# A change to a kernel

A Trainium2 kernel in raw Bass. Each change is traced through the code before it is run; then its result is given, and at the end why.

## The inputs

From the reference program:

~~~python
kernel_name = 'mk_sandwich_d1_jaxref_r8_baf5f8'
~~~

The reference program's inputs, by name, type and shape:

~~~text
L0_attn_x: float32 [4, 1024, 128]
L0_attn_w_qkv: float32 [384, 128]
L0_attn_w_out: float32 [128, 128]
L0_attn_sorf_signs: float32 [16, 4, 3, 64]
L0_attn_sorf_scales: float32 [16, 4, 64]
L0_ffn_gate_w: float32 [8, 128]
L0_ffn_gate_b: float32 [8]
L0_ffn_w1: float32 [8, 128, 512]
L0_ffn_b1: float32 [8, 512]
L0_ffn_w2: float32 [8, 512, 128]
L0_ffn_b2: float32 [8, 128]
~~~

## The kernel

This version passes the check below. Parts that the changes do not touch are left out, as marked.

~~~python
from contextlib import ExitStack
import numpy as np
import concourse.bass as bass
from concourse import mybir
F32 = mybir.dt.float32
F16 = mybir.dt.float16
I32 = mybir.dt.int32
U32 = mybir.dt.uint32
ALU = mybir.AluOpType
ACT = mybir.ActivationFunctionType
AX = mybir.AxisListType
P = 128
NC, L, E = 4, 1024, 128
NT = L // P
CH = 4
NH, D, M = 16, 8, 32
HG = P // M
NG = NH // HG
W = HG * (D + 1)
SP_ = 64
HALF = D // 2
GH = HG * HALF
SLOTS = 4
NX, HID = 8, 512
HC = HID // P
N = NC * L
TT = N // P
NB = (2 * N + NX * (P - 1)) // P
LN_EPS = 1e-5
DEN_EPS = 1e-6
CHUNKS = TT // CH
UN = 8
HB = 4
HOT = 4
ROUNDS = -(-(NB + 2) // UN)
def bc(ap, axis, n):
    shape = list(ap.shape)
    shape.insert(axis, n)
    return ap.unsqueeze(axis).to_broadcast(shape)
def sandwich_kernel(nc, x, wqk, wv, wo, sgn1, sgn2, sgn3, scl, gate_w, gate_b, w1, b1, w2, b2,
# ... lines 41 to 43 left out
    xn_d = nc.dram_tensor("xn_rows", (N, E), F32, kind="Internal").ap()
    y_d = nc.dram_tensor("y_rows", (2 * N + UN * P, E), F32, kind="Internal").ap()
    xn_v = xn_d.rearrange("(t p) e -> p t e", p=P)
    y_v = y_d[0:2 * N, :].rearrange("(t p) e -> p t e", p=P)
    with ExitStack() as ctx:
        def sb(name, shape, dt=F32):
            return ctx.enter_context(nc.sbuf_tensor(name, shape, dt))
        def sem(name):
            return ctx.enter_context(nc.semaphore(name))
        bank = [ctx.enter_context(nc.psum_tensor(f"bank{i}", [P, 512], F32)) for i in range(8)]
        T_BANK, V_BANK, Z_BANK, S_BANK = bank[0], bank[1], bank[2], bank[3]
        QK_BANK, PHI_BANK = bank[4:6], bank[6:8]
        RT_BANK = V_BANK, QK_BANK[0], V_BANK, QK_BANK[1]
        LAST_BANK = PHI_BANK[0]
# ... lines 58 to 104 left out
        x2T = sb("x2T", [P, 2, 512])
        w1_sb, w2_sb = sb("w1_sb", [P, NX, HID]), sb("w2_sb", [P, NX, HC, E])
        w1c = sb("w1c", [P, 2, HID])
        b1_sb, b1_all = sb("b1_sb", [64, P]), sb("b1_all", [P, P], F16)
        b1_h = sb("b1_h", [64, P], F16)
# ... lines 110 to 138 left out
        eb3, ebf, ebp = sb("eb3", [1, NB, NX]), sb("ebf", [1, NB]), sb("ebp", [1, UN * (ROUNDS + 1)])
        words_f, words_i = sb("words_f", [1, 2, ROUNDS + 1]), sb("words_i", [1, ROUNDS + 1], I32)
        next_i = sb("next_i", [1, ROUNDS], I32)
        ix = sb("ix", [P, 6, NB])
        idx = sb("idx", [P, 2, NB], U32)
        gat_i, sca_i = sb("gat_i", [P, UN], U32), sb("sca_i", [P, UN], U32)
        taken = [0]
        def carve(a, b, dt=F32):
            words = a * b * (1 if dt == F32 else 2) // (1 if dt == F32 else 4)
            flat = qphi[:, :, :].rearrange("p g l -> p (g l)")[:, taken[0]:taken[0] + words]
            taken[0] += words
            return (flat if dt == F32 else flat.bitcast(dt)).rearrange("p (a b) -> p a b", a=a)
        xg, xgT = carve(UN, E), carve(2, E)
        hid, y_sb = carve(2, HID), carve(UN, E)
        XG_BANK, H_BANK, Y_BANK = bank[0:2], bank[4:6], bank[6:8]
        IDX_BANK, RANK_BANK, TOTAL_BANK = bank[2], bank[4], bank[5]
# ... lines 155 to 157 left out
        s = {k: sem(k) for k in (
            "route_const", "sm_sub", "sm_exp", "masks", "ranked", "hot_ready", "hot_part", "hot_tile", "hot_used", "sel_ready", "bias_ready", "idx_done",
            "idx_ready", "eb_ready", "gi_ready", "si_ready", "xg_done", "xg_copied", "w1_ready", "h_done", "hid_ready",
            "y_done", "y_ready", "u_done", "f_var", "f_rstd", "f_norm",
            "o_ready", *(f"{k}_land{i}" for k in "gs" for i in range(UN)),
            "y_ld0", "y_ld1", "carried", "f_bias", "o_st",
# ... lines 164 to 172 left out
        S = type("Sems", (), s)
        block = ctx.enter_context(nc.Block())
        def drive(step):
            step(-1, False, False, True)
            step(0, False, True, True)
            return step
        @block.sync
        def _(sp):
# ... lines 181 to 197 left out
            for half in range(2):
                sp.dma_start(b2_sb[32 * half:32 * half + NX, :], b2).then_inc(S.ld_b, 16)
            sp.dma_start(w1_sb[:, :, :], w1.rearrange("x p f -> p x f")).then_inc(S.ld_w, 16)
            sp.dma_start(w2_sb[:, :, :, :], w2.rearrange("x (c p) o -> p x c o", p=P)).then_inc(S.ld_w, 16)
            def store(c, h):
                sp.wait_ge(S.xn2_ready, 2 * c + h + 1)
                sp.dma_start(xn_v[:, bass.ds(NT * c + CH * h, CH), :], xn2[:, h, :, :])\
                    .then_inc(S.xn_st1 if h else S.xn_st0, 16)
            def step(c, prev, cur, nxt):
                if prev:
                    store(c - 1, 0)
                    store(c - 1, 1)
# ... lines 210 to 216 left out
            def load(k, q):
                for half, dst in enumerate((y1, y2)):
                    sp.dma_start(dst[:, bass.ds(CH * k, CH), :], y_v[:, bass.ds(TT * half + CH * k, CH), :])\
                        .then_inc(S.y_ld1 if q else S.y_ld0, 16)
            load(0, 0)
# ... lines 222 to 226 left out
            with sp.Fori(0, CHUNKS) as k:
                sp.wait_ge(S.o_ready, k + 1)
                sp.dma_start(out_d[:, bass.ds(CH * k, CH), :], y2[:, bass.ds(CH * k, CH), :]).then_inc(S.o_st, 16)
            sp.wait_ge(S.o_st, 16 * CHUNKS)
        @block.gpsimd
        def _(pool):
            own = [0]
            def settle(ins):
                ins.then_inc(S.pool_own, 1)
                own[0] += 1
                pool.wait_ge(S.pool_own, own[0])
# ... lines 238 to 260 left out
            def selectors():
                pool.memset(sel2[:, :, :], 0.0)
                settle(pool.memset(sel1[:, :, :, :], 0.0))
                for half in range(2):
                    settle(pool.affine_select(out=sel1[:, :, :, :], in_=sel1[:, :, :, :], compare_op=ALU.not_equal,
                                              fill=1.0, base=-32 * half, channel_multiplier=1,
                                              pattern=[[-HC, NX], [-1, HC], [0, P]]))
                    ins = pool.affine_select(out=sel2[:, :, :], in_=sel2[:, :, :], compare_op=ALU.not_equal,
                                             fill=1.0, base=-32 * half, channel_multiplier=1,
                                             pattern=[[-1, NX], [0, P]])
                    settle(ins)
                pool.tensor_copy(carrier[0:1, 1:2], mhalf[0:1, 0:1]).then_inc(S.sel_ready, 1)
            def power(src, dst, h, have, value, done):
                pool.wait_ge(have, value)
                pool.tensor_tensor(dst[:, h, :], src[:, h, :], mhalf[:, :], ALU.pow).then_inc(done, 1)
            def add_rotated(c, p):
                pool.wait_ge(S.rope_read, 4 * c + p + 1)
                if p >= 2 or not (isinstance(c, int) and c == 0):
                    pool.wait_ge(S.rl_ready, 4 * c + p - 1)
                for h in range(2):
# ... lines 281 to 288 left out
            def rot_low(c, p):
                pool.wait_ge(S.rh_ready, 4 * c + p + 1)
                parts = rot4[:, 2 * p:2 * p + 2, :, :, :, :].rearrange("p t a g s x -> p (t a g) s x")
                pool.tensor_tensor(parts[:, :, 1, :], rot[:, p % 2, :].rearrange("p (b x) -> p b x", x=2 * GH),
                                   parts[:, :, 0, :], ALU.subtract).then_inc(S.rl_ready, 1)
            def add_x(c, h):
                pool.wait_ge(S.z_read, 2 * c + h + 1)
                pool.tensor_tensor(x2_sb[:, bass.ds(NT * c + CH * h, CH), :],
                                   x_sb[:, bass.ds(NT * c + CH * h, CH), :], z_sb[:, h, :, :],
                                   ALU.add).then_inc(S.x2_ready, 1)
            def scale_v(c, h):
                pool.wait_ge(S.e_ready, 2 * c + h + 1)
                pool.wait_ge(S.v_copied, 2 * c + h + 1)
                ts = slice(CH * h, CH * h + CH)
                pool.tensor_tensor(
                    vext[:, ts, :].rearrange("p t (h d) -> p (t h) d", d=D + 1)[:, :, 0:D],
                    v_sb[:, ts, :].rearrange("p t (h d) -> p (t h) d", d=D),
                    bc(ek[:, ts, :].rearrange("p t h -> p (t h)"), 2, D),
                    ALU.mult).then_inc(S.vext_ready, 1)
            def step(c, prev, cur, nxt):
                if prev:
                    power(zvp, zr, 0, S.z_var, 2 * c - 1, S.z_rstd)
                if nxt:
                    for h in range(2):
                        power(vpe, rstd, h, S.ln1_var, 2 * c + 3 + h, S.ln1_rstd)
                if isinstance(c, int) and c == 0:
                    route_constants()
                if prev:
# ... lines 317 to 352 left out
            def hot_tiles(m, q):
                pool.wait_ge(S.hot_ready, m + 1)
                at = slice(HOT * m, HOT * m + HOT) if isinstance(m, int) else bass.ds(HOT * m, HOT)
                pool.tensor_tensor(hot_b[:, q, :, 1, :], hot_a[:, q, :, :], bc(jtab[:, at], 2, NB), ALU.mult)\
                    .then_inc(S.hot_tile, 1)
            selectors()
# ... lines 359 to 361 left out
            def block_step(n, i):
                if i % 2:
                    return
                fixed = isinstance(n, int)
                gathers = [j for j in range(2) if not fixed or n + j < NB]
                scatters = [j for j in range(2) if not fixed or LAG <= n + j < NB + LAG]
                if gathers:
                    pool.wait_ge(S.gi_ready, n + gathers[-1] + 1)
                if scatters:
                    pool.wait_ge(S.y_ready, n + scatters[-1] - LAG + 1)
                if not (fixed and n == 0):
                    pool.wait_ge(S.carried, n)
                pool.tensor_tensor(carrier[0:1, 1:2], mhalf[0:1, 0:1], mhalf[0:1, 0:1], ALU.add)\
                    .then_inc(S.carried, 2)
                for j in gathers:
                    pool.indirect_dma_start(
                        out=xg[:, i + j, :], out_offset=None, in_=xn_d,
                        in_offset=bass.IndirectOffsetOnAxis(ap=gat_i[:, i + j:i + j + 1], axis=0))\
                        .then_inc(s[f"g_land{i + j}"], 16)
                for j in scatters:
                    k = (i + j - LAG) % UN
                    pool.indirect_dma_start(
                        out=y_d, out_offset=bass.IndirectOffsetOnAxis(ap=sca_i[:, k:k + 1], axis=0),
                        in_=y_sb[:, k, :], in_offset=None).then_inc(s[f"s_land{k}"], 16)
            rounds(pool, block_step, NB + LAG, 2 * UN)
            def power_f(k, q):
                pool.wait_ge(S.f_var, k + 1)
                pool.tensor_tensor(zr[:, q, :], zvp[:, q, :], mhalf[:, :], ALU.pow).then_inc(S.f_rstd, 1)
                pool.wait_ge(S.f_rstd, k + 1)
                pool.tensor_tensor(zb[:, q, :], zm[:, q, :], zr[:, q, :], ALU.mult).then_inc(S.f_bias, 1)
            def add_x2(k):
                pool.wait_ge(S.f_norm, k + 1)
                ts = bass.ds(CH * k, CH)
                pool.tensor_tensor(y2[:, ts, :], x2_sb[:, ts, :], y1[:, ts, :], ALU.add).then_inc(S.o_ready, 1)
            power_f(0, 0)
# ... lines 397 to 404 left out
        def _(act):
            def copy(src, dst, have, value, done):
                act.wait_ge(have, value)
                act.activation(dst, src, ACT.Copy).then_inc(done, 1)
            def features_k(c, t):
                act.wait_ge(S.pk_done, NT * c + t + 1)
                act.activation(kphi[:, t, :], PHI_BANK[t % 2][:, :], ACT.Exp).then_inc(S.ek_done, 1)
            def features_q(c, j):
                act.wait_ge(S.pq_done, 2 * NG * c + j + 1)
                h, g = j // NG, j % NG
                act.activation(qphi[:, g, 512 * h:512 * h + 512], PHI_BANK[j % 2][:, :],
                               ACT.Exp).then_inc(S.eq_done, 1)
            def square(c, p):
                act.wait_ge(S.rot_ready, 4 * c + p + 1)
                if p >= 2:
                    act.wait_ge(S.nrm_ready, 4 * c + p - 1)
                else:
                    if not (isinstance(c, int) and c == 0):
                        act.wait_ge(S.nrm_ready, 4 * c + p - 1)
                act.activation(sq[:, p % 2, :], rot[:, p % 2, :], ACT.Square).then_inc(S.sq_done, 1)
            def rot_high(c, p):
                act.wait_ge(S.rot_ready, 4 * c + p + 1)
                act.activation(rot4[:, 2 * p:2 * p + 2, :, :, 0:SLOTS:2, :].rearrange("p t a g s x -> p (t a g) s x"),
                               bc(rot[:, p % 2, :].rearrange("p (b x) -> p b x", x=2 * GH), 2, 2), ACT.Copy)\
                    .then_inc(S.rh_ready, 1)
            def factors(c, h):
                act.wait_ge(S.nrm_ready, 4 * c + 2 * h + 2)
                ts = slice(CH * h, CH * h + CH)
                act.activation(eq_all[:, bass.ds(NT * c + CH * h, CH), :], nrm[:, ts, 0, :], ACT.Exp, scale=-0.5)
                act.activation(vext[:, ts, :].rearrange("p t (h d) -> p t h d", d=D + 1)[:, :, :, D],
                               nrm[:, ts, 1, :], ACT.Exp, scale=-0.5)
                act.activation(ek[:, ts, :], nrm[:, ts, 1, :], ACT.Exp, scale=-0.5).then_inc(S.e_ready, 1)
            def copy_rot(c, p, q):
                act.wait_ge(S.rt_done, 8 * c + 4 * q + p + 1)
                act.activation((qT if q else kT)[:, :, 2 * P * p:2 * P * p + 2 * P],
                               RT_BANK[p][:, :].bitcast(F16).rearrange("p (g t) -> p g t", g=NG), ACT.Copy)\
                    .then_inc(S.rt_copied, 1)
            def copy_v(c, h):
                copy(V_BANK[:, :], v_sb[:, CH * h:CH * h + CH, :].rearrange("p t f -> p (t f)"),
                     S.v_done, 2 * c + h + 1, S.v_copied)
# ... lines 445 to 513 left out
            def hot_parts(m, q):
                act.wait_ge(S.hot_ready, m + 1)
                act.activation(hot_b[:, q, :, 0, :], hot_a[:, q, :, :], ACT.Copy, scale=part1[:, 0:1])\
                    .then_inc(S.hot_part, 1)
            act.wait_ge(S.route_const, 1)
            hot_groups(act, hot_parts)
            def block_step(n, i):
                if not (isinstance(n, int) and (n < 1 or n > NB)):
                    act.wait_ge(S.h_done, n)
                    act.activation(hid[:, (i - 1) % 2, :], H_BANK[(i - 1) % 2][:, :], ACT.Relu)\
                        .then_inc(S.hid_ready, 1)
                if isinstance(n, int) and n == 5:
                    act.wait_ge(S.sm_sub, 1)
                    act.activation(expo, prob, ACT.Exp).then_inc(S.sm_exp, 1)
            rounds(act, block_step, NB + 2, UN)
            def weigh(k, q):
                act.wait_ge(S.y_ld1 if q else S.y_ld0, 16 * (k - q) + 32)
                for t in range(CH):
                    at = bass.ds(CH * k + t, 1)
                    ins = act.activation(tile(y1, at), tile(y1, at), ACT.Copy, scale=gates[:, 0, at])
                ins.then_inc(S.u_done, 1)
            def normalise(k, q):
                act.wait_ge(S.f_bias, k + 1)
                for t in range(CH):
                    at = bass.ds(CH * k + t, 1)
                    ins = act.activation(tile(y1, at), tile(y2, at), ACT.Identity, scale=zr[:, q, t:t + 1],
                                         bias=zb[:, q, t:t + 1])
                ins.then_inc(S.f_norm, 1)
# ... lines 542 to 550 left out
        def _(pe):
            pe.wait_ge(S.pool_const, 1)
            def transposes(dst, tiles, done):
                for i, src in enumerate(tiles):
                    ins = pe.transpose(dst[:, P * i:P * i + P], src, ident[:, :])
                ins.then_inc(done, 1)
            def x_transposes(c, h):
                pe.wait_ge(S.xn_ready, 2 * c + h + 1)
                transposes(T_BANK if h else V_BANK, [xn[:, CH * h + t, :] for t in range(CH)], S.xt_done)
            def project(c, p):
                pe.wait_ge(S.xt_copied, 2 * c + p // 2 + 1)
                if p >= 2 or not (isinstance(c, int) and c == 0):
                    pe.wait_ge(S.rope_read, 4 * c + p - 1)
                for t in (2 * p, 2 * p + 1):
                    ins = pe.matmul(QK_BANK[p % 2][:, 2 * E * (t % 2):2 * E * (t % 2 + 1)],
                                    xT[:, P * t:P * t + P], wqk_sb[:, :], start=True, stop=True)
                ins.then_inc(S.qk_done, 1)
            def project_v(c, h):
                if h:
                    pe.wait_ge(S.v_copied, 2 * c + 1)
                for t in range(CH):
                    ins = pe.matmul(V_BANK[:, E * t:E * t + E], xT[:, P * (CH * h + t):P * (CH * h + t) + P],
                                    wv_sb[:, :], start=True, stop=True)
                ins.then_inc(S.v_done, 1)
            def rot_transposes(c, p, q):
                dst = RT_BANK[p][:, :].bitcast(F16)
                for g in range(NG):
                    for t in range(2):
                        at = 2 * P * g + P * t
                        ins = pe.transpose(dst[:, at:at + P],
                                           rot4[:, 2 * p + t, 1 - q, g, :, :].rearrange("p s x -> p (s x)"),
                                           ident16[:, :])
                ins.then_inc(S.rt_done, 1)
            def phi_k(c, t):
                for g in range(NG):
                    ins = pe.matmul(PHI_BANK[t % 2][:, P * g:P * g + P], kT[:, g, P * t:P * t + P], sorf[:, g, :],
                                    start=True, stop=True, skip_group_check=True)
                ins.then_inc(S.pk_done, 1)
            def sums(c, t):
                pe.wait_ge(S.ek_done, NT * c + t + 1)
                if t % CH == 0:
                    pe.wait_ge(S.vext_ready, 2 * c + t // CH + 1)
                if t == 0 and not (isinstance(c, int) and c == 0):
                    pe.wait_ge(S.s_ready, c)
                    if not (isinstance(c, int) and c == 1):
                        pe.wait_ge(S.lg_read, 2 * c - 2)
                for g in range(NG):
# ... lines 598 to 602 left out
            def phi_q(c, j):
                if j < 2:
                    pe.wait_ge(S.ek_done, NT * c + NT - 1 + j)
                else:
                    pe.wait_ge(S.eq_done, 2 * NG * c + j - 1)
                h, g = j // NG, j % NG
                pe.matmul(PHI_BANK[j % 2][:, :], sorf[:, g, :], qT[:, g, 512 * h:512 * h + 512],
                          start=True, stop=True).then_inc(S.pq_done, 1)
# ... lines 611 to 624 left out
            def att_transposes(c, h):
                pe.wait_ge(S.nu_read, 4 * c + 2 * h + 2)
                transposes(T_BANK, [att[:, CH * h + t, :] for t in range(CH)], S.at_done)
            def out_project(c, h, dst=Z_BANK):
                pe.wait_ge(S.at_copied, 2 * c + h + 1)
                for t in range(CH):
                    ins = pe.matmul(dst[:, E * t:E * t + E], attT[:, h, P * t:P * t + P], wo_sb[:, :],
                                    start=True, stop=True)
                ins.then_inc(S.z_done, 1)
            def second_transform():
                pe.wait_ge(S.u_ready, 1)
                pe.matmul(PHI_BANK[0][0:SP_, 0:P], had_sb[:, :], u2[:, :], start=True, stop=True)\
                    .then_inc(S.t2_done, 1)
            def third_transform():
                pe.wait_ge(S.u_ready, 2)
                for g in range(NG):
                    ins = pe.matmul(PHI_BANK[1][:, M * g:M * g + M],
                                    u3[:, g, :, :, :].rearrange("p s h x -> p (s h x)"),
                                    had_sb[:, 0:M], start=True, stop=True, skip_group_check=True)
                ins.then_inc(S.t3_done, 1)
            def x2_transposes(c, h):
                pe.wait_ge(S.xn2_ready, 2 * c + h + 1)
                transposes(T_BANK, [xn2[:, h, t, :] for t in range(CH)], S.x2t_done)
            def logits(c, h):
                pe.wait_ge(S.x2t_copied, 2 * c + h + 1)
                for t in range(CH):
                    ins = pe.matmul((S_BANK if h else Z_BANK)[:, NX * t:NX * t + NX], x2T[:, h, P * t:P * t + P], gw_sb[:, :],
                                    start=True, stop=True)
                ins.then_inc(S.lg_done, 1)
            def step(c, prev, cur, nxt):
                for t in range(NT):
# ... lines 656 to 678 left out
                    if nxt and t == 5:
# ... lines 680 to 682 left out
                        x_transposes(c + 1, 1)
                        if not cur:
                            second_transform()
                            pe.wait_ge(S.ld_proj, 32)
# ... lines 687 to 692 left out
                        if j == 0:
                            pe.wait_ge(S.rt_copied, 8 * c + 8)
                        phi_q(c, j)
                        if j < 2:
                            sums(c, NT - 2 + j)
                    if nxt and j == 0:
                        project_v(c + 1, 0)
                    if prev and j == 0:
                        if nxt:
                            pe.wait_ge(S.xt_copied, 2 * c + 4)
                        x2_transposes(c - 1, 0)
                    if nxt and j == 2:
                        project(c + 1, 2)
                    if prev and j == 3:
                        pe.wait_ge(S.z_read, 2 * c if cur else 2 * c - 1)
                        logits(c - 1, 0)
                    if nxt and j == 4:
                        project(c + 1, 3)
                        project_v(c + 1, 1)
                if cur:
                    outputs(c, 0)
                    outputs(c, 1)
                if prev:
                    pe.wait_ge(S.x2t_copied, 2 * c - 1)
                    x2_transposes(c - 1, 1)
                if nxt:
                    pe.wait_ge(S.rl_ready, 4 * c + 5)
                    pe.wait_ge(S.v_copied, 2 * c + 4)
                    rot_transposes(c + 1, 0, 0)
                if cur:
                    outputs(c, 2)
                if nxt:
                    pe.wait_ge(S.rope_read, 4 * c + 7)
                    pe.wait_ge(S.rl_ready, 4 * c + 6)
                    rot_transposes(c + 1, 1, 0)
                    if not cur:
                        third_transform()
                if cur:
                    outputs(c, 3)
                    if prev:
                        pe.wait_ge(S.x2t_copied, 2 * c)
                    att_transposes(c, 0)
                if nxt:
                    pe.wait_ge(S.rt_copied, 8 * c + 9)
                    pe.wait_ge(S.rl_ready, 4 * c + 7)
                    rot_transposes(c + 1, 2, 0)
                if prev:
                    logits(c - 1, 1)
                if cur:
                    if prev:
                        pe.wait_ge(S.lg_read, 2 * c - 1)
                    else:
                        pe.wait_ge(S.ld_gate, 64)
                    out_project(c, 0)
                if nxt:
                    pe.wait_ge(S.rope_read, 4 * c + 8)
                    pe.wait_ge(S.rl_ready, 4 * c + 8)
                    rot_transposes(c + 1, 3, 0)
            step(-1, False, False, True)
            pe.wait_ge(S.sorf_ready, 1)
            step(0, False, True, True)
            with pe.Fori(1, NC - 1) as c:
                step(c, True, True, True)
            step(NC - 1, True, True, False)
            step(NC, True, False, False)
            pe.wait_ge(S.masks, 1)
            pe.wait_ge(S.route_const, 1)
            pe.matmul(RANK_BANK[:, 0:TT * NX], tri16[:, :], mask16[:, :], start=True, stop=True)
            pe.matmul(TOTAL_BANK[:, 0:TT * NX], ones16[:, :], mask16[:, :], start=True, stop=True).then_inc(S.ranked, 1)
            def place(m, q):
                pe.wait_ge(S.hot_part, m + 1)
                pe.wait_ge(S.hot_tile, m + 1)
                for i in range(HOT):
                    ins = pe.matmul(IDX_BANK[:, 0:2 * NB], hot_r[:, q, i, :],
                                    hot_b[:, q, i, :, :].rearrange("p c b -> p (c b)"),
                                    start=(isinstance(m, int) and m + i == 0), stop=False, skip_group_check=True)
                ins.then_inc(S.hot_used, 1)
            hot_groups(pe, place)
            def gather_transposes(b, i):
                q = i % 2
                pe.wait_ge(s[f"g_land{i}"], landed(b, i))
                pe.transpose(XG_BANK[q][:, 0:E], xg[:, i, :], ident[:, :]).then_inc(S.xg_done, 1)
            def hidden(b, q, e):
                pe.wait_ge(S.xg_copied, b + 1)
                pe.wait_ge(S.w1_ready, b + 1)
                pe.matmul(H_BANK[q][:, :], b1_all[:, :],
                          sel1[:, bass.ds(e, 1), :, :].rearrange("p o c t -> p (o c t)"),
                          start=True, stop=False, skip_group_check=True)
                for c in range(HC):
                    dst = H_BANK[q][:, P * c:P * c + P]
                    ins = pe.matmul(dst, w1c[:, q, P * c:P * c + P],
                                    xgT[:, q, :], start=False, stop=True, skip_group_check=True)
                ins.then_inc(S.h_done, 1)
            def output(b, q, e, between):
                pe.wait_ge(S.hid_ready, b + 1)
                dst = Y_BANK[q]
                for c in range(HC):
                    pe.matmul(dst[:, 0:E], hid[:, q, P * c:P * c + P],
                              w2_sb[:, bass.ds(e, 1), c, :].rearrange("p o f -> p (o f)"),
                              start=(c == 0), stop=False, skip_group_check=True)
                    if c == 0:
                        between()
                pe.matmul(dst[:, 0:E], sel2[:, bass.ds(e, 1), :].rearrange("p o t -> p (o t)"), b2_all[:, :],
                          start=False, stop=True, skip_group_check=True).then_inc(S.y_done, 1)
            pe.wait_ge(S.eb_ready, 1)
            pe.wait_ge(S.sel_ready, 1)
            pe.wait_ge(S.bias_ready, 1)
            pe.wait_ge(S.ld_w, 32)
            expert_of, word = {}, []
            def unpack(k):
                if k <= UN:
                    expert_of[k - 2] = pe.snap((word[0] >> (3 * k)) & (NX - 1))
            def block_step(n, i):
                if not (isinstance(n, int) and n >= NB):
                    gather_transposes(n, i)
                if not (isinstance(n, int) and (n < 1 or n > NB)):
                    hidden(n - 1, (i - 1) % 2, expert_of[i - 1])
                if not (isinstance(n, int) and n < 2):
                    output(n - 2, i % 2, expert_of[i - 2], lambda: unpack(i + 2))
                else:
                    unpack(i + 2)
            def expert_round(n, count):
                at = slice(n // UN, n // UN + 1) if isinstance(n, int) else bass.ds(n // UN, 1)
                _, word[:] = nc.values_load_multi_w_load_instructions(
                    words_i[0:1, at], engines=(pe.engine,), min_val=0, max_val=NX ** (UN + 1) - 1)
                for k in range(2):
                    unpack(k)
            rounds(pe, block_step, NB + 2, UN, expert_round)
        @block.vector
        def _(dve):
            done = [0]
            base = [0]
            def mark(ins):
                ins.then_inc(S.dve_done, 1)
                done[0] += 1
            def settle():
                dve.wait_ge(S.dve_done, base[0] + done[0])
            def statistics(tiles, st, m, v, h, ready, minus_mean=None):
                for t, src in enumerate(tiles):
                    ins = dve.bn_stats(st[:, h, t, :], src)
                mark(ins)
                settle()
                if minus_mean is None:
                    dve.tensor_copy(carrier[:, 0:1], mhalf[:, 0:1])
                for t in range(CH):
                    ins = dve.bn_aggr(m[:, h, t, :], st[:, h, t, :])
                mark(ins)
                settle()
                if minus_mean is not None:
                    dve.tensor_scalar(minus_mean[:, h, :], m[:, h, :, 0], -1.0, None, ALU.mult)
                dve.tensor_scalar(v[:, h, :], m[:, h, :, 1], LN_EPS, None, ALU.add).then_inc(ready, 1)
            def normalise(dst, src, m, r, h, finished):
                for t in range(CH):
                    ins = dve.tensor_scalar(dst[t], src[t], m[:, h, t, 0:1], r[:, h, t:t + 1],
                                            ALU.subtract, ALU.mult)
                ins.then_inc(finished, 1)
            def x_tiles(c, h):
                return [x_sb[:, bass.ds(NT * c + CH * h + t, 1), :].rearrange("p o e -> p (o e)")
                        for t in range(CH)]
            def rope(c, p):
                dve.wait_ge(S.qk_done, 4 * c + p + 1)
                if p >= 2:
                    dve.wait_ge(S.rot_ready, 4 * c + p - 1)
                elif not (isinstance(c, int) and c == 0):
                    dve.wait_ge(S.rot_ready, 4 * c + p - 1)
                qk = QK_BANK[p % 2]
                dve.tensor_tensor(rc[:, p % 2, :].rearrange("p (t r i) -> p t r i", t=2, i=HALF),
                                  qk[:, :].rearrange("p (t r i) -> p t r i", t=2, i=HALF),
                                  bc(cos_sb[:, 2 * p:2 * p + 2, :], 2, 2 * E // HALF), ALU.mult)
                for h in range(2):
                    dst, src = (b.rearrange("p (t a h f) -> p t a h f", t=2, a=2, h=2)[:, :, :, k]
                                for b, k in ((rs_[:, p % 2, :], h), (qk[:, :], 1 - h)))
                    ins = dve.tensor_tensor(dst, src, bc(sin_sb[:, 2 * p:2 * p + 2, h, :], 2, 2), ALU.mult)
                ins.then_inc(S.rope_read, 1)
            def squares(c, p):
                dve.wait_ge(S.sq_done, 4 * c + p + 1)
                dve.tensor_reduce(
                    nrm[:, 2 * p:2 * p + 2, :, :].rearrange("p t a (g h) -> p (t a g) h", g=NG),
                    sq[:, p % 2, :].rearrange("p (b s h i) -> p b h s i", s=2, h=HG, i=HALF),
                    AX.XY, ALU.add).then_inc(S.nrm_ready, 1)
            def mask_sums(c):
                dve.wait_ge(S.s_done, c + 1)
                dve.tensor_tensor(s_sb[:, :].rearrange("p (g w) -> p g w", g=NG)[:, :, 0:W],
                                  S_BANK[:, 0:NG * W].rearrange("p (g w) -> p g w", g=NG),
                                  bc(sm_sb[:, :], 1, NG), ALU.mult).then_inc(S.s_ready, 1)
            def divide(c, n):
                dve.wait_ge(S.nu_done, 4 * c + n + 1)
                nu = PHI_BANK[n % 2][:, 0:2 * NG * W].rearrange("p (t h d) -> p t h d", t=2, d=D + 1)
                eqs = eq_all[:, bass.ds(NT * c + 2 * n, 2), :]
                d0, d1, d2, d3 = (den[:, n % 2, k, :, :] for k in range(4))
                mark(dve.scalar_tensor_tensor(out=d0, in0=nu[:, :, :, D], scalar=1.0 / M, in1=eqs,
                                              op0=ALU.mult, op1=ALU.mult))
                settle()
                mark(dve.tensor_scalar(d1, d0, DEN_EPS, None, ALU.max))
                settle()
                mark(dve.reciprocal(d2, d1))
                settle()
                mark(dve.scalar_tensor_tensor(out=d3, in0=d2, scalar=1.0 / M, in1=eqs,
                                              op0=ALU.mult, op1=ALU.mult))
                settle()
                dve.tensor_tensor(
                    att[:, 2 * n:2 * n + 2, :].rearrange("p t (h d) -> p (t h) d", d=D),
                    nu.rearrange("p t h d -> p (t h) d")[:, :, 0:D],
                    bc(d3.rearrange("p t h -> p (t h)"), 2, D), ALU.mult).then_inc(S.nu_read, 1)
            def z_statistics(c, h, src=Z_BANK):
                dve.wait_ge(S.z_done, 2 * c + h + 1)
                statistics([src[:, E * t:E * t + E] for t in range(CH)], zst, zmv, zvp, h, S.z_var)
            def z_normalise(c, h, src=Z_BANK):
                dve.wait_ge(S.z_rstd, 2 * c + h + 1)
                normalise([z_sb[:, h, t, :] for t in range(CH)], [src[:, E * t:E * t + E] for t in range(CH)],
                          zmv, zr, h, S.z_read)
            def x2_tiles(c, h):
                return [x2_sb[:, bass.ds(NT * c + CH * h + t, 1), :].rearrange("p o e -> p (o e)")
                        for t in range(CH)]
            def y_statistics(c, h):
                dve.wait_ge(S.x2_ready, 2 * c + h + 1)
                statistics(x2_tiles(c, h), yst, ymv, yvp, h, S.y_var)
            def y_normalise(c, h):
                dve.wait_ge(S.y_rstd, 2 * c + h + 1)
                if not (isinstance(c, int) and c == 0):
                    dve.wait_ge(S.xn_st1 if h else S.xn_st0, 16 * c)
                normalise([xn2[:, h, t, :] for t in range(CH)], x2_tiles(c, h), ymv, yr, h, S.xn2_ready)
            def read_logits(c, h):
                dve.wait_ge(S.lg_done, 2 * c + h + 1)
                dve.tensor_tensor(logit[:, bass.ds(NT * c + CH * h, CH), :],
                                  (S_BANK if h else Z_BANK)[:, 0:NX * CH].rearrange("p (t e) -> p t e", e=NX),
                                  bc(gb_sb[:, :], 1, CH), ALU.add).then_inc(S.lg_read, 1)
# ... lines 920 to 979 left out
            def by_head(ap):
                return ap.rearrange("k (s h i) -> k s h i", s=2, i=HALF)
# ... lines 982 to 1017 left out
            squares(0, 3)
            dve.wait_ge(S.ld_gate, 64)
            dve.wait_ge(S.x_rest, 16)
            step(0, False, True, True)
            base[0], done[0] = done[0], 0
            start = base[0]
            with dve.Fori(1, NC - 1) as c:
                base[0] = start + (c - 1) * MARKS
                step(c, True, True, True)
                assert done[0] == MARKS, done[0]
            base[0], done[0] = start + (NC - 2) * MARKS, 0
            step(NC - 1, True, True, False)
            halves = (0, Z_BANK), (1, LAST_BANK)
            for h, src in halves:
                z_statistics(NC - 1, h, src)
            for h, src in halves:
                z_normalise(NC - 1, h, src)
            for h, _ in halves:
                y_statistics(NC - 1, h)
            for h, _ in halves:
                y_normalise(NC - 1, h)
            dve.wait_ge(S.ld_b, 64)
            dve.wait_ge(S.route_const, 1)
            for src, high, dst in ((b1_sb, b1_h, b1_all), (b2_sb, b2_h, b2_all)):
                mark(dve.tensor_copy(high[:, :], src[:, :]))
                settle()
                dve.tensor_copy(dst[0:32, :], src[0:32, :])
                ins = dve.tensor_tensor(dst[32:64, :], src[32:64, :], high[32:64, :], ALU.subtract)
            ins.then_inc(S.bias_ready, 1)
            for h, _ in halves:
                read_logits(NC - 1, h)
            def link(ins):
                mark(ins)
                settle()
            def choose(src, one, k):
                link(dve.tensor_reduce(red[:, k, :], src, AX.X, ALU.max))
                link(dve.tensor_tensor(tokens(hit), src, bc(red[:, k, :], 2, NX), ALU.is_equal))
                link(dve.tensor_tensor(tokens(cand), tokens(hit), bc(tie[:, :], 1, TT), ALU.mult))
                link(dve.tensor_reduce(red[:, 2 + k, :], tokens(cand), AX.X, ALU.max))
                link(dve.tensor_tensor(tokens(one), tokens(cand), bc(red[:, 2 + k, :], 2, NX), ALU.is_equal))
            dve.wait_ge(S.route_const, 1)
            dve.wait_ge(S.lg_read, 2 * NC)
            lg = logit[:, :, :]
            pr, ex = tokens(prob), tokens(expo)
            choose(lg, one1, 0)
            link(dve.scalar_tensor_tensor(out=prob2, in0=one1, scalar=-FAR,
                                          in1=lg.rearrange("p t e -> p (t e)"), op0=ALU.mult, op1=ALU.add))
            choose(tokens(prob2), one2, 1)
            dve.tensor_tensor(mask16[:, :], one1, one2, ALU.add).then_inc(S.masks, 1)
            dve.wait_ge(S.ranked, 1)
            link(dve.tensor_copy(experts(tot), TOTAL_BANK[:, 0:TT * NX].rearrange("p (t e) -> p e t", e=NX)))
            link(dve.tensor_tensor_scan(cum, fresh[:, :], tot, 0.0, ALU.mult, ALU.add))
            dve.tensor_copy(count[:, :], experts(cum)[:, :, TT - 1])
            link(dve.tensor_tensor(excl, cum, tot, ALU.subtract))
            link(dve.tensor_tensor(experts(cmp8), bc(count[:, :], 2, TT), bc(steps128[:, :], 1, NX), ALU.is_gt))
            link(dve.tensor_reduce(nblk[:, :], experts(cmp8), AX.X, ALU.add))
            link(dve.tensor_tensor_scan(bend[:, :], ones8[:, :], nblk[:, :], 0.0, ALU.mult, ALU.add))
            link(dve.tensor_tensor(nblk[:, :], bend[:, :], nblk[:, :], ALU.subtract))
            link(dve.scalar_tensor_tensor(out=experts(cmp8), in0=bc(nblk[:, :], 2, TT), scalar=float(P),
                                          in1=experts(excl), op0=ALU.mult, op1=ALU.add))
            link(dve.tensor_tensor(tokens(slot3), RANK_BANK[:, 0:TT * NX].rearrange("p (t e) -> p t e", e=NX),
                                   cmp8.rearrange("p (e t) -> p t e", e=NX), ALU.add))
            for k, one in enumerate((one1, one2)):
                link(dve.tensor_tensor(hit, one, slot3, ALU.mult))
                link(dve.tensor_reduce(slots[:, k, :], tokens(hit), AX.X, ALU.add))
            link(dve.tensor_copy(slot_i[:, :, :], slots[:, :, :]))
            dve.tensor_scalar(blk_i[:, :, :], slot_i[:, :, :], 7, None, ALU.arith_shift_right)
            link(dve.tensor_scalar(row_i[:, :, :], slot_i[:, :, :], P - 1, None, ALU.bitwise_and))
            dve.tensor_copy(blk[:, :], blk_i[:, :, :].rearrange("p k t -> p (k t)"))
            link(dve.tensor_copy(row[:, :], row_i[:, :, :].rearrange("p k t -> p (k t)")))
            def make_hot(m, q):
                if not (isinstance(m, int) and m < HB):
                    dve.wait_ge(S.hot_used, m - HB + 1)
                at = slice(HOT * m, HOT * m + HOT) if isinstance(m, int) else bass.ds(HOT * m, HOT)
                dve.tensor_tensor(hot_a[:, q, :, :], bc(iota_b[:, :], 1, HOT), bc(blk[:, at], 2, NB), ALU.is_equal)
                ins = dve.tensor_tensor(hot_r[:, q, :, :], bc(iota_r[:, :], 1, HOT), bc(row[:, at], 2, P),
                                        ALU.is_equal)
                ins.then_inc(S.hot_ready, 1)
            hot_groups(dve, make_hot)
            dve.wait_ge(S.hot_used, 2 * TT // HOT)
            v, w, a, b_, c_, d_ = (ix[:, i, :] for i in range(6))
            link(dve.tensor_copy(w, IDX_BANK[:, 0:NB]))
            link(dve.scalar_tensor_tensor(out=v, in0=IDX_BANK[:, NB:2 * NB], scalar=float(P), in1=w,
                                          op0=ALU.mult, op1=ALU.add))
            dve.tensor_scalar(a, v, float(N), float(N), ALU.is_gt, ALU.mult)
            link(dve.scalar_tensor_tensor(out=b_, in0=v, scalar=1.0, in1=spare[:, 0:NB],
                                          op0=ALU.is_lt, op1=ALU.mult))
            dve.tensor_tensor(c_, v, a, ALU.subtract)
            link(dve.tensor_tensor(d_, v, b_, ALU.add))
            dve.tensor_scalar(idx[:, 0, :], c_, -1.0, 0.0, ALU.add, ALU.max)
            link(dve.tensor_scalar(idx[:, 1, :], d_, -1.0, None, ALU.add))
            word = []
            def expert_word(n, count):
                at = slice(n // UN, n // UN + 1) if isinstance(n, int) else bass.ds(n // UN, 1)
                _, word[:] = nc.values_load_multi_w_load_instructions(
                    words_i[0:1, at], engines=(dve.engine,), min_val=0, max_val=NX ** (UN + 1) - 1)
            def block_step(n, i):
                q = i % 2
                if not (isinstance(n, int) and (n < 1 or n > NB)):
                    e = dve.snap((word[0] >> (3 * (i + 1))) & (NX - 1))
                    dve.tensor_copy(w1c[:, 1 - q, :], w1_sb[:, bass.ds(e, 1), :].rearrange("p o f -> p (o f)"))\
                        .then_inc(S.w1_ready, 1)
                if not (isinstance(n, int) and n >= NB):
                    dve.wait_ge(S.xg_done, n + 1)
                    dve.tensor_copy(xgT[:, q, :], XG_BANK[q][:, 0:E]).then_inc(S.xg_copied, 1)
                    if not (isinstance(n, int) and n >= NB - UN):
                        next_rows(bass.ds(n + UN, 1), i)
                if not (isinstance(n, int) and n < 2):
                    dve.wait_ge(S.y_done, n - 1)
                    k = (i - 2) % UN
                    if not (isinstance(n, int) and n < UN + 2):
                        dve.wait_ge(s[f"s_land{k}"], scattered(n - 2, k))
                    dve.tensor_copy(sca_i[:, k:k + 1], idx[:, 1, bass.ds(n - 2, 1)])
                    dve.tensor_copy(y_sb[:, k, :], Y_BANK[q][:, 0:E]).then_inc(S.y_ready, 1)
                if isinstance(n, int):
                    softmax(n)
            def softmax(n):
                if n == 3:
                    dve.tensor_tensor(pr, lg, bc(red[:, 0, :], 2, NX), ALU.subtract).then_inc(S.sm_sub, 1)
                if n == 6:
                    dve.wait_ge(S.sm_exp, 1)
                    link(dve.tensor_reduce(red[:, 4, :], ex, AX.X, ALU.add))
                    link(dve.reciprocal(red[:, 5, :], red[:, 4, :]))
                if n == 7:
                    mark(dve.tensor_tensor(pr, ex, bc(red[:, 5, :], 2, NX), ALU.mult))
                if n == 8:
                    settle()
                if n in (8, 9):
                    k = n - 8
                    link(dve.tensor_tensor(hit, (one1, one2)[k], prob, ALU.mult))
                    link(dve.tensor_reduce(gates[:, k, :], tokens(hit), AX.X, ALU.add))
            def next_rows(at, i):
                dve.tensor_copy(gat_i[:, i:i + 1], idx[:, 0, at]).then_inc(S.gi_ready, 1)
            for b in range(UN):
                next_rows(slice(b, b + 1), b)
            link(dve.tensor_tensor(eb3[:, :, :], bc(iota_bf[:, :], 2, NX), bc(bend[0:1, :], 1, NB), ALU.is_ge))
            link(dve.tensor_reduce(ebf[:, :], eb3[:, :, :], AX.X, ALU.add))
            link(dve.tensor_scalar(ebp[:, 2:NB + 2], ebf[:, :], float(NX - 1), None, ALU.min))
            of_round = [ebp[:, k:k + UN * ROUNDS + 1:UN] for k in range(UN)]
            words = of_round[UN - 1]
            for k in range(UN - 2, -1, -1):
                part = words_f[:, k % 2, :]
                link(dve.scalar_tensor_tensor(out=part, in0=words, scalar=float(NX), in1=of_round[k],
                                              op0=ALU.mult, op1=ALU.add))
                words = part
            link(dve.tensor_copy(words_i[:, :], words))
            link(dve.tensor_scalar(next_i[:, :], words_i[:, 1:], NX - 1, 3 * UN, ALU.bitwise_and,
                                   ALU.logical_shift_left))
            dve.tensor_tensor(words_i[:, 0:ROUNDS], words_i[:, 0:ROUNDS], next_i[:, :], ALU.bitwise_or)\
                .then_inc(S.eb_ready, 1)
            dve.wait_ge(S.eb_ready, 1)
            dve.wait_ge(S.ld_w, 32)
            rounds(dve, block_step, NB + 2, 2 * UN, expert_word)
            def combine(k, q):
                dve.wait_ge(S.u_done, k + 1)
                for t in range(CH):
                    at = slice(CH * k + t, CH * k + t + 1)
                    ins = dve.scalar_tensor_tensor(out=tile(y2, at), in0=tile(y2, at), scalar=gates[:, 1, at],
                                                   in1=tile(y1, at), op0=ALU.mult, op1=ALU.add)
                mark(ins)
                settle()
                if k >= 2:
                    dve.wait_ge(S.f_bias, k - 1)
                statistics([tile(y2, slice(CH * k + t, CH * k + t + 1)) for t in range(CH)], zst, zmv, zvp, q,
                           S.f_var, zm)
            for k in range(CHUNKS):
                combine(k, k % 2)
MARKS = 28
FAR = 1e30
LAG = 8
def tile(t, at):
    return t[:, at, :].rearrange("p o e -> p (o e)")
def hot_groups(engine, group):
    for m in range(HB):
        group(m, m)
    with engine.Fori(1, 2 * TT // HOT // HB) as k:
        for q in range(HB):
            group(HB * k + q, q)
def rounds(engine, step, end, head, before=None):
    loops = (NB - UN) // UN
    for start in range(0, head, UN):
        if before:
            before(start, UN)
        for i in range(UN):
            step(start + i, i)
    with engine.Fori(head // UN, loops) as k:
        m = UN * k
        if before:
            before(m, UN)
        for i in range(UN):
            step(m + i, i)
    for start in range(UN * loops, end, UN):
        count = min(UN, end - start)
        if before:
            before(start, count)
        for i in range(count):
            step(start + i, i)
def landed(b, i):
    return (b - i) * (16 // UN) + 16
def scattered(b, i):
    return (b - i) * (16 // UN)
def _constants():
    had = np.ones((1, 1), np.float32)
    while had.shape[0] < SP_:
        had = np.block([[had, had], [had, -had]]).astype(np.float32)
    rows = np.arange(P)
    half, head, i = rows // (P // 2), rows // HALF % NH, rows % HALF
    hadp = np.ascontiguousarray(had[:, 2 * i + half])
    hmask = ((rows // HALF % HG)[:, None] == np.arange(HG)).astype(np.float32)
    smask = (rows[:, None] // M == np.arange(W) // (D + 1)).astype(np.float32)
    freqs = (np.float32(10000.0) ** (-np.arange(0, D, 2, dtype=np.float32) / np.float32(D))).astype(np.float32)
    ang = np.maximum(np.arange(L, dtype=np.float32) - 1, 0)[:, None] * freqs
    cos, sin = np.cos(ang), np.sin(ang)
    sint = np.stack([np.tile(-sin, (1, NH)), np.tile(sin, (1, NH))], axis=1)
    def tiles(a):
        return np.ascontiguousarray(a.reshape(NT, P, *a.shape[1:]).swapaxes(0, 1).astype(np.float32))
    return dict(had=had, hadp=hadp, hmask=hmask, smask=smask, cost=tiles(cos), sint=tiles(sint))
def kernel(L0_attn_x, L0_attn_w_qkv, L0_attn_w_out, L0_attn_sorf_signs, L0_attn_sorf_scales,
           L0_ffn_gate_w, L0_ffn_gate_b, L0_ffn_w1, L0_ffn_b1, L0_ffn_w2, L0_ffn_b2):
    import concourse.bacc as bacc
    from concourse.bass_utils import run_bass_kernel_spmd
    a = {k: np.asarray(v) for k, v in dict(
        x=L0_attn_x, qkv=L0_attn_w_qkv, wo=L0_attn_w_out, signs=L0_attn_sorf_signs,
        scales=L0_attn_sorf_scales, gate_w=L0_ffn_gate_w, gate_b=L0_ffn_gate_b, w1=L0_ffn_w1,
        b1=L0_ffn_b1, w2=L0_ffn_w2, b2=L0_ffn_b2).items()}
    qk = a["qkv"][:2 * E].reshape(2, NH, HALF, 2, E).transpose(4, 0, 3, 1, 2).reshape(E, 2 * E)
    signs = a["signs"][:, 0]
    arrays = dict(
        x=a["x"].reshape(N, E), wqk=qk, wv=a["qkv"][2 * E:].T, wo=a["wo"].T,
        sgn1=signs[:, 0, :D].reshape(NH, HALF, 2).transpose(2, 0, 1).reshape(1, P),
        sgn2=signs[:, 1].T, sgn3=signs[:, 2].T, scl=a["scales"][:, 0, :M].reshape(1, NH * M),
        gate_w=a["gate_w"].T, gate_b=a["gate_b"].reshape(1, NX), w1=a["w1"],
        b1=a["b1"], w2=a["w2"], b2=a["b2"], **_constants())
    nc = bacc.Bacc("TRN2", target_bir_lowering=False, num_devices=1)
    named = {f"in_{k}": np.ascontiguousarray(v) for k, v in arrays.items()}
    args = [nc.dram_tensor(k, v.shape, mybir.dt.from_np(v.dtype), kind="ExternalInput").ap()
            for k, v in named.items()]
    out = nc.dram_tensor("out", (N, E), F32, kind="ExternalOutput").ap()
    sandwich_kernel(nc, *args, out)
    got = run_bass_kernel_spmd(nc, [named], core_ids=[0])
    return got.results[0]["out"].reshape(NC, L, E)
~~~

## The check

Each version is built for the chip and then run in the instruction-level simulator with its race detector on. The run must end, and the outputs must be finite and agree with the reference within bounds. A version can fail by a data race, a semaphore race, a deadlock, NaN or inf, wrong values, a read of memory that it has not written, or a refusal by the build. The simulator fills memory that was never written with NaN and refuses most reads of bytes that still belong to an earlier tile.

## Change 1, to the kernel above

~~~diff
--- before.py
+++ after.py
@@ -785,6 +785,8 @@
                 ins.then_inc(S.h_done, 1)
             def output(b, q, e, between):
                 pe.wait_ge(S.hid_ready, b + 1)
+                if not (isinstance(b, int) and b < 2):
+                    pe.wait_ge(S.y_ready, b - 1)
                 dst = Y_BANK[q]
                 for c in range(HC):
                     pe.matmul(dst[:, 0:E], hid[:, q, P * c:P * c + P],
@@ -814,7 +816,7 @@
             def expert_round(n, count):
                 at = slice(n // UN, n // UN + 1) if isinstance(n, int) else bass.ds(n // UN, 1)
                 _, word[:] = nc.values_load_multi_w_load_instructions(
-                    words_i[0:1, at], engines=(pe.engine,), min_val=0, max_val=NX ** (UN + 1) - 1)
+                    words_i[0:1, at], engines=(pe.engine,), min_val=0, max_val=NX ** (UN + 2) - 1)
                 for k in range(2):
                     unpack(k)
             rounds(pe, block_step, NB + 2, UN, expert_round)
@@ -1110,16 +1112,15 @@
             def expert_word(n, count):
                 at = slice(n // UN, n // UN + 1) if isinstance(n, int) else bass.ds(n // UN, 1)
                 _, word[:] = nc.values_load_multi_w_load_instructions(
-                    words_i[0:1, at], engines=(dve.engine,), min_val=0, max_val=NX ** (UN + 1) - 1)
+                    words_i[0:1, at], engines=(dve.engine,), min_val=0, max_val=NX ** (UN + 2) - 1)
             def block_step(n, i):
                 q = i % 2
-                if not (isinstance(n, int) and (n < 1 or n > NB)):
-                    e = dve.snap((word[0] >> (3 * (i + 1))) & (NX - 1))
-                    dve.tensor_copy(w1c[:, 1 - q, :], w1_sb[:, bass.ds(e, 1), :].rearrange("p o f -> p (o f)"))\
-                        .then_inc(S.w1_ready, 1)
                 if not (isinstance(n, int) and n >= NB):
                     dve.wait_ge(S.xg_done, n + 1)
                     dve.tensor_copy(xgT[:, q, :], XG_BANK[q][:, 0:E]).then_inc(S.xg_copied, 1)
+                    e = dve.snap((word[0] >> (3 * (i + 2))) & (NX - 1))
+                    dve.tensor_copy(w1c[:, q, :], w1_sb[:, bass.ds(e, 1), :].rearrange("p o f -> p (o f)"))\
+                        .then_inc(S.w1_ready, 1)
                     if not (isinstance(n, int) and n >= NB - UN):
                         next_rows(bass.ds(n + UN, 1), i)
                 if not (isinstance(n, int) and n < 2):
@@ -1161,7 +1162,7 @@
                                               op0=ALU.mult, op1=ALU.add))
                 words = part
             link(dve.tensor_copy(words_i[:, :], words))
-            link(dve.tensor_scalar(next_i[:, :], words_i[:, 1:], NX - 1, 3 * UN, ALU.bitwise_and,
+            link(dve.tensor_scalar(next_i[:, :], words_i[:, 1:], NX * NX - 1, 3 * UN, ALU.bitwise_and,
                                    ALU.logical_shift_left))
             dve.tensor_tensor(words_i[:, 0:ROUNDS], words_i[:, 0:ROUNDS], next_i[:, :], ALU.bitwise_or)\
                 .then_inc(S.eb_ready, 1)
~~~

### Trace

1. Hunks in order.
 - `output`: for b not a literal below 2, PE also waits `S.y_ready >= b - 1` before writing `Y_BANK[q]` (banks 6, 7).
 - `expert_round`: the PE word bound goes from 8^9-1 to 8^10-1.
 - `expert_word`: the same bound on DVE.
 - DVE `block_step`: the `w1c` copy moves from trip n for block n-1 (slot `1 - q`, shift 3(i+1), before the `xg_done` wait) to trip n for block n (slot `q`, shift 3(i+2), after that wait and the `xgT` copy). It touches `w1c`, `w1_ready` and the position of the copy relative to the Y copy.
 - `next_i`: mask 7 becomes 63, still shifted by 24.

2. Constants. N = 4096, NB = (8192 + 8*127)//128 = 71, ROUNDS = ceil(73/8) = 10. `rounds` has loops = 7. PE runs trips 0-7 fixed, 8-55 in the loop, 56-72 fixed. DVE (head 16) runs 0-15 fixed, 16-55 in the loop, 56-72 fixed.

3. PE wait, counts. `output(b)` runs on PE trip b+2 and uses bank 6 + b%2, last filled by block b-2. DVE trip n copies block n-2 and increments `y_ready` once, so `y_ready >= b-1` means that blocks 0 to b-2 are copied. Trip 4 (b=2) asks for 1: block 0 copied. First loop trip 8 (b=6) asks for 5: blocks 0-4. Trip 72 (b=70) asks for 69: blocks 0-68. All values are positive and name exactly the previous occupant of the bank.

4. Was that wait needed? Formerly `hid_ready >= b+1` followed `h_done`, then `w1_ready >= b+1`, which came from DVE trip b+1, behind the Y copy of block b-2 in trip b. Now `w1_ready` number b+1 comes from trip b before that trip's Y copy, so the old chain no longer covers bank b%2 by itself; up to b = 69, `hidden(b+1)` waits for `w1_ready` number b+2, which comes behind that copy, ahead of `output(b)`, but `output(70)` has no such `hidden` before it. The added wait on the copy's own increment replaces it. The Trainium skill's PSUM page makes an overlap of two engines in one bank and quadrant an error, and guarding by bank is its rule; the wait does so.

5. Word layout. `ebp[:, 2:NB+2]` puts block j at index j+2. Horner from k=7 down to 0 puts index 8r+k at bits 3k of word r. Block n = 8r+i is at k = i+2, matching the new shift. For i=6 and 7, k is 8 and 9, that is bits 24-29, filled from k=0 and 1 of word r+1 by the mask 63. Checks: n=0 reads k=2, index 2, block 0; n=15 (r=1, i=7) reads k=9, word 2's k=1, index 17, block 15; n=70 (r=8, i=6) reads k=8, word 9's k=0, index 72, block 70. Correct at each.

6. Does the wider word overflow or lose bits? The unextended word is below 2^24, exact in fp32. 63<<24 is 0x3F000000, so the combined value is at most 2^30-1, positive in int32 and equal to the new bound. The scalar-operand page of the Trainium skill says that bitwise and logical-shift operations are exact on the raw 32-bit lane, so the AND, shift and OR lose nothing. `link` settles `next_i` before the OR. PE's `unpack` still masks with 7 and uses k up to 8, so bits 27-29 do not disturb it. The initialisation of `ebp` outside 2..72 is left out; the old words already consumed the same indices.

7. Is `w1c[:, q]` overwritten while PE reads it? The previous occupant is block n-2, read by `hidden(n-2)` on PE trip n-1. The DVE copy follows `dve.wait_ge(S.xg_done, n + 1)`, incremented by `gather_transposes(n)` at the start of PE trip n, later in PE order. The tensor-engine page says that matmuls complete in program order, and the transpose is such an instruction. Its increment therefore implies that `hidden(n-2)` has finished reading. For n=2, `xg_done >= 3` follows `hidden(0)`. `hidden(n-1)`, which may run at the same time, reads the other slot.

8. Reader side. `hidden(b)` waits `w1_ready >= b+1` and uses slot b%2; DVE's (b+1)th increment is now attached to the copy of block b into slot b%2. Totals: formerly n=1..71, now n=0..70, 71 either way. `w1_sb` was loaded before (`ld_w` 32), and `words_i` is waited through `eb_ready` before `expert_word`.

9. What else leaned on the later `w1_ready`?
 - `XG_BANK`: transpose n reuses block n-2's bank; PE trip n-1 already waited `xg_copied >= n-1` in `hidden(n-2)`.
 - `H_BANK`: `hidden(b)` follows `output(b-2)` on PE, which waited `hid_ready >= b-1`, after ACT read that bank.
 - `hid`: ACT writes block b after `h_done >= b+1`, from matmuls behind `output(b-2)` in PE order.
 - `xgT`: the argument of step 7.
 - `gat_i`, `xg`: `next_rows` still follows `xg_done`, and Pool waits `gi_ready`.
 - `y_sb`, `sca_i`: `s_land` and `y_ready`, unaltered.
 None loses its guard.

10. Deadlock? PE trip n issues transpose n, then `hidden(n-1)`, needing DVE trip n-1, whose waits before the copies ask for transpose n-1 and earlier DVE work. `output(n-2)` needs `y_ready >= n-3`, from DVE trip n-2; that trip needs `y_done >= n-3`, given by `output(n-4)` on PE trip n-2. All point backward. The Pool chain: DVE trip n needs the scatter of block n-10, issued by Pool in the pair at or before trip n-2, asking at most for `y_ready` n-8 and `gi_ready` n, given by DVE trips n-7 and n-9. No cycle. At the end, output 70 needs `y_ready` 69, from DVE trip 70, which PE trip 70 feeds.

11. Legality and neighbours. `w1c` and `w1_sb` are the same SBUF operands on DVE, start partition 0; the dynamic index remains masked to 0..7. The adjacent `xgT` copy shares no bytes with `w1c`. The extra PE wait uses an affine loop value as the other waits do. `y_ready` has one producing engine, DVE, whose increments are in queue order; a second waiting engine adds no competing increment.

12. Weighing. Only unprinted register pressure and initialisers remain outside view. The riskiest access is the write of `Y_BANK[b%2]` by `output(b)` after the advance of `w1_ready`; `pe.wait_ge(S.y_ready, b - 1)` closes it. The early `w1c` write is closed by the `xg_done` wait. The forecast is that the version passes.

Verdict before the run: it passes the check (chance of passing: 92 in 100).

### Result

The version passed the check. It also gave the right result on a Trainium2 chip.

## Why change 1 passed

A near version failed with a data race:

~~~text
PsumBankConflict: PSUM bank conflict (core 0): PE WRITE(bank6) and the earlier DVE READ(bank6) both use PSUM bank 6, partitions 0-31, and nothing orders them: the earlier instruction is DVE instruction #958 and engine PE is only synchronized with DVE instructions through #956.
Prior Instruction I-6359 : DVE TensorCopy out=[dt.float32@qphi_set+2816:[[4096, 128], [1, 128]]] in=[dt.float32@bank6_set:[[512, 128], [1, 128]]]  update:S[y_ready]++1
[cut]
~~~

From that version to this one:

~~~diff
--- before.py
+++ after.py
@@ -786,4 +786,6 @@
             def output(b, q, e, between):
                 pe.wait_ge(S.hid_ready, b + 1)
+                if not (isinstance(b, int) and b < 2):
+                    pe.wait_ge(S.y_ready, b - 1)
                 dst = Y_BANK[q]
                 for c in range(HC):
~~~

The weak place is the PSUM bank that `output(b)` overwrites: `Y_BANK[b % 2]`, last filled by block b-2 and read by DVE's `dve.tensor_copy(y_sb[:, k, :], Y_BANK[q][:, 0:E]).then_inc(S.y_ready, 1)`. In the kernel before the change nothing in `output` waited for that copy. The order came through `w1_ready`: the `w1c` copy of block b was issued on DVE trip b+1, after the Y copy of trip b, and `hidden(b)` waited for it.

`pe.wait_ge(S.y_ready, b - 1)` replaces the lost order: b-1 increments mean that blocks 0 to b-2 are copied.

The near version lacks only this wait, and its message shows the gap: PE writes bank6 while a DVE TensorCopy out of bank6, the one that updates `y_ready`, is not ordered; PE is synchronized only through DVE #956 and the copy is #958. The rule, two engines in one bank and quadrant must be ordered, is in the Trainium skill's PSUM page and in the message. The wait cannot deadlock: the copies it asks for depend only on work of earlier trips, as step 10 traces.

The trace in hindsight. The forecast was right. Step 4 decided it: it named the chain through `w1_ready` that the move cut and the wait that replaces it. The near version's message confirms that cut.

A recount of step 10: "`y_ready` n-8 and `gi_ready` n, given by DVE trips n-7 and n-9". The Pool pair at trips n-3 and n-2 or n-2 and n-1 asks at most for `y_ready` n-8, which is block n-9, copied on DVE trip n-7; that part holds. `gi_ready` n is the index of block n-1, given on trip n-9; this holds too.

Step 6 left open the initialisation of `ebp`, on left-out lines; the pass settles it for the tested inputs.

To carry over. When a copy that signals a semaphore is moved ahead of another copy on the same engine, check which PSUM bank reuse was ordered only through that later signal, and that a wait which covers the bank reader, such as one on its own increment, takes its place with the right count.
